# Expert-input hand-off of a pipelined attention and soft-tree FFN kernel: x_hi taken straight from PSUM, with the second layernorm's statistics, transposes and weight low-part splits rescheduled across engines

A Trainium2 kernel in raw Bass, reviewed for correctness before it was run.

## The reference

~~~python
import numpy as np
import jax
import jax.numpy as jnp
def _softmax(x, axis=-1):
    return jax.nn.softmax(x, axis=axis)
def _gelu(x):
    return jax.nn.gelu(x, approximate=True)
def _silu(x):
    return jax.nn.silu(x)
def _sigmoid(x):
    return jax.nn.sigmoid(x)
def _layernorm(x, axis=-1, eps=1e-05):
    m = jnp.mean(x, axis=axis, keepdims=True)
    v = jnp.var(x, axis=axis, keepdims=True)
    return (x - m) / jnp.sqrt(v + eps)
def _scatter_add(tgt, idx, src, axis=0):
    return tgt.at[idx].add(src)
def _segment_sum(src, seg, n):
    return jax.ops.segment_sum(src, seg, n)
kernel_name = 'mk_lm_tower_d1_tok_ids512_r4_4409b7'
def setup_inputs(seed: int=0):
    np.random.seed(seed)
    _w = jnp.asarray
    def _rec_inputs():
        import jax
        import jax.numpy as jnp
        _rk = jax.random.key(seed)
        x = jax.random.randint(jax.random.fold_in(_rk, 1), (16, 128), 0, 12564, jnp.int32)
        return x
    x = _rec_inputs()
    def _L0_tok_setup():
        import jax, jax.numpy as jnp
        import numpy as np
        VOCAB = 50257
        EMBED = 128
        key = jax.random.key(seed)
        k1, k2 = jax.random.split(key)
        x = jax.random.randint(k1, (8, 512), 0, VOCAB, dtype=jnp.int64 if jax.config.jax_enable_x64 else jnp.int32)
        w = jax.random.normal(k2, (VOCAB, EMBED), dtype=jnp.float32)
        return {'x': x, 'w': w}
    _L0_tok_all = _L0_tok_setup()
    _L0_tok_in = {k: v for k, v in _L0_tok_all.items() if k in ('w',)}
    del _L0_tok_all
    def _L0_attn_setup():
        import jax, jax.numpy as jnp
        import numpy as np
        B, N, IN_F, OUT_F, HEAD_D = (4, 1024, 128, 128, 64)
        THRESHOLD_LAMBDA_MIN = 0.001
        key = jax.random.key(seed)
        kx, kq, kk, kv = jax.random.split(key, 4)
        x = jax.random.normal(kx, (B, N, IN_F), dtype=jnp.float32)
        s = 1.0 / np.sqrt(IN_F)
        Wq = jax.random.uniform(kq, (HEAD_D, IN_F), dtype=jnp.float32, minval=-s, maxval=s)
        Wk = jax.random.uniform(kk, (HEAD_D, IN_F), dtype=jnp.float32, minval=-s, maxval=s)
        Wv = jax.random.uniform(kv, (OUT_F, IN_F), dtype=jnp.float32, minval=-s, maxval=s)
        log_lambda = jnp.zeros((1,), dtype=jnp.float32)
        return {'x': x, 'Wq': Wq, 'Wk': Wk, 'Wv': Wv, 'log_lambda': log_lambda}
    _L0_attn_all = _L0_attn_setup()
    _L0_attn_in = {k: v for k, v in _L0_attn_all.items() if k in ('Wq', 'Wk', 'Wv', 'log_lambda')}
    del _L0_attn_all
    def _L0_ffn_setup():
        import jax, jax.numpy as jnp
        import numpy as np
        DIM, DEPTH, MULT = (128, 3, 4)
        E = 2 ** DEPTH
        HID = MULT * DIM
        B, S = (4, 256)
        def _leaf_probs(flat_x, rw, rb):
            n_tok = flat_x.shape[0]
            leaf = jnp.ones((n_tok, 1), dtype=flat_x.dtype)
            for d in range(DEPTH):
                off, n = (2 ** d - 1, 2 ** d)
                logits = flat_x @ rw[off:off + n].T + rb[off:off + n]
                p = jax.nn.sigmoid(logits)
                leaf = (leaf[:, :, None] * jnp.stack([1.0 - p, p], axis=2)).reshape(n_tok, 2 * n)
            return leaf
        key = jax.random.key(seed)
        ks = jax.random.split(key, 7)
        sd = 1.0 / np.sqrt(DIM)
        sh = 1.0 / np.sqrt(HID)
        return {'x': jax.random.normal(ks[0], (B, S, DIM), dtype=jnp.float32), 'rw': jax.random.normal(ks[1], (E - 1, DIM), dtype=jnp.float32) * sd, 'rb': jax.random.normal(ks[2], (E - 1,), dtype=jnp.float32) * sd, 'w1': jax.random.normal(ks[3], (E, DIM, HID), dtype=jnp.float32) * sd, 'b1': jax.random.normal(ks[4], (E, HID), dtype=jnp.float32) * sd, 'w2': jax.random.normal(ks[5], (E, HID, DIM), dtype=jnp.float32) * sh, 'b2': jax.random.normal(ks[6], (E, DIM), dtype=jnp.float32) * sh}
    _L0_ffn_all = _L0_ffn_setup()
    _L0_ffn_in = {k: v for k, v in _L0_ffn_all.items() if k in ('rw', 'rb', 'w1', 'b1', 'w2', 'b2')}
    del _L0_ffn_all
    return {'x': x, 'L0_tok_w': _L0_tok_in['w'], 'L0_attn_Wq': _L0_attn_in['Wq'], 'L0_attn_Wk': _L0_attn_in['Wk'], 'L0_attn_Wv': _L0_attn_in['Wv'], 'L0_attn_log_lambda': _L0_attn_in['log_lambda'], 'L0_ffn_rw': _L0_ffn_in['rw'], 'L0_ffn_rb': _L0_ffn_in['rb'], 'L0_ffn_w1': _L0_ffn_in['w1'], 'L0_ffn_b1': _L0_ffn_in['b1'], 'L0_ffn_w2': _L0_ffn_in['w2'], 'L0_ffn_b2': _L0_ffn_in['b2']}
def reference(x, L0_tok_w, L0_attn_Wq, L0_attn_Wk, L0_attn_Wv, L0_attn_log_lambda, L0_ffn_rw, L0_ffn_rb, L0_ffn_w1, L0_ffn_b1, L0_ffn_w2, L0_ffn_b2):
    import jax
    import jax.numpy as jnp
    def _L0_tok_ref(x, w):
        import jax, jax.numpy as jnp
        import numpy as np
        VOCAB = 50257
        EMBED = 128
        return jnp.take(w, x, axis=0)
    def _L0_attn_ref(x, Wq, Wk, Wv, log_lambda):
        import jax, jax.numpy as jnp
        import numpy as np
        B, N, IN_F, OUT_F, HEAD_D = (4, 1024, 128, 128, 64)
        THRESHOLD_LAMBDA_MIN = 0.001
        Q = jnp.einsum('bni,di->bnd', x, Wq)
        K = jnp.einsum('bni,di->bnd', x, Wk)
        V = jnp.einsum('bni,oi->bno', x, Wv)
        q_sq = jnp.sum(Q * Q, axis=-1)
        k_sq = jnp.sum(K * K, axis=-1)
        cross = jnp.einsum('bnd,bmd->bnm', Q, K)
        dist_sq = jnp.maximum(q_sq[:, :, None] + k_sq[:, None, :] - 2.0 * cross, 0.0)
        lam = jnp.clip(jnp.exp(log_lambda[0]), THRESHOLD_LAMBDA_MIN, None)
        logits = -dist_sq / (2.0 * lam * lam)
        attn = jax.nn.softmax(logits, axis=-1)
        out = jnp.einsum('bnm,bmo->bno', attn, V)
        return out
    def _L0_ffn_ref(x, rw, rb, w1, b1, w2, b2):
        import jax, jax.numpy as jnp
        import numpy as np
        DIM, DEPTH, MULT = (128, 3, 4)
        E = 2 ** DEPTH
        HID = MULT * DIM
        B, S = (4, 256)
        def _leaf_probs(flat_x, rw, rb):
            n_tok = flat_x.shape[0]
            leaf = jnp.ones((n_tok, 1), dtype=flat_x.dtype)
            for d in range(DEPTH):
                off, n = (2 ** d - 1, 2 ** d)
                logits = flat_x @ rw[off:off + n].T + rb[off:off + n]
                p = jax.nn.sigmoid(logits)
                leaf = (leaf[:, :, None] * jnp.stack([1.0 - p, p], axis=2)).reshape(n_tok, 2 * n)
            return leaf
        b, s, dim = x.shape
        flat_x = x.reshape(b * s, dim)
        leaf_probs = _leaf_probs(flat_x, rw, rb)
        h = jnp.einsum('nd,edh->neh', flat_x, w1) + b1[None]
        h = jax.nn.gelu(h, approximate=False)
        y = jnp.einsum('neh,ehd->ned', h, w2) + b2[None]
        out = jnp.einsum('ned,ne->nd', y, leaf_probs)
        return out.reshape(b, s, dim)
    h = _L0_tok_ref(x, L0_tok_w)
    h = h + _L0_attn_ref(_layernorm(h, axis=-1), L0_attn_Wq, L0_attn_Wk, L0_attn_Wv, L0_attn_log_lambda)
    h = h + _L0_ffn_ref(_layernorm(h, axis=-1), L0_ffn_rw, L0_ffn_rb, L0_ffn_w1, L0_ffn_b1, L0_ffn_w2, L0_ffn_b2)
    return h
_drawn_inputs = setup_inputs
def setup_inputs(seed=0):
    import zlib
    import numpy as np
    out = dict(_drawn_inputs(seed))
    spreads = {}
    factors = {'L0_ffn_rb': 4.41, 'L0_ffn_b2': 3.03}
    for name, (base, spread) in spreads.items():
        noise = np.random.default_rng([zlib.crc32(name.encode()), seed]).standard_normal(out[name].shape)
        drawn = base * np.exp(spread * noise) if base else spread * noise
        out[name] = jnp.asarray(drawn.astype(out[name].dtype))
    for name, factor in factors.items():
        out[name] = (out[name] * factor).astype(out[name].dtype)
    return out
~~~

## The kernel before

This version passed the check below.

~~~python
import concourse.bass as bass
from concourse import mybir
from collections import namedtuple
from contextlib import ExitStack
def kernel_body(
    nc: bass.Bass,
    x: bass.AP,
    tok_w: bass.AP,
    wq: bass.AP,
    wk: bass.AP,
    wv: bass.AP,
    log_lambda: bass.AP,
    rw: bass.AP,
    rb: bass.AP,
    w1: bass.AP,
    b1: bass.AP,
    w2: bass.AP,
    b2: bass.AP,
    out: bass.AP,
):
    f32 = mybir.dt.float32
    f32r = mybir.dt.float32r
    i32 = mybir.dt.int32
    ALU = mybir.AluOpType
    ACT = mybir.ActivationFunctionType
    AX = mybir.AxisListType
    P = 128
    NB, S = x.shape
    D = tok_w.shape[1]
    HD = wq.shape[0]
    E, _, HID = w1.shape
    NODES = rw.shape[0]
    GB = 4
    G = NB // GB
    N = GB * S
    KT = HID // P
    UT = 2
    UPE = KT // UT
    U = E * UPE
    HS = 4
    AUG = HD + 2
    LN_EPS = 1e-5
    LAM_MIN = 0.001
    ROWS = NODES + E + E * KT
    assert S == P and D == P and N * 4 == 2048 and UPE == 2
    b1_rows = b1.rearrange("e (k p) -> (e k) p", p=P)
    w2_d = w2.rearrange("e (k p) d -> e p k d", p=P)
    out_d = out.rearrange("b p d -> p b d")
    leaf_d = nc.dram_tensor("leaf_scratch", (G, E, N), f32, kind="Internal").ap()
    ctx = ExitStack()
    with ctx:
        def sb(name, shape, dt=f32):
            return ctx.enter_context(nc.sbuf_tensor(name, shape, dt))
        def sem(name):
            return ctx.enter_context(nc.semaphore(name))
        ident = sb("ident", [P, P])
        ids_rows = sb("ids_rows", [32, S], i32)
        ids_cols = sb("ids_cols", [P, 32], i32)
        h = sb("h", [P, NB, D])
        wqk_rows = sb("wqk_rows", [P, D])
        wv_rows = sb("wv_rows", [P, D])
        small_rows = sb("small_rows", [P, D])
        wqkv_t = sb("wqkv_t", [P, 2 * HD + D])
        small_t = sb("small_t", [P, ROWS])
        rb_bc = sb("rb_bc", [P, NODES])
        lam = sb("lam", [P, 6])
        neg_half = sb("neg_half", [P, NB])
        w1_raw = sb("w1_raw", [P, E, HID])
        w2_raw = sb("w2_raw", [P, E, KT, D])
        w1_hi = sb("w1_hi", [P, E, HID], f32r)
        w1_lo = sb("w1_lo", [P, E, HID], f32r)
        w2_hi = sb("w2_hi", [P, E, KT, D], f32r)
        w2_lo = sb("w2_lo", [P, E, KT, D], f32r)
        stats = [sb("stats_attn", [P, NB, 6]), sb("stats_ffn", [P, GB, 6])]
        moment = [sb("moment_attn", [P, NB, 2]), sb("moment_ffn", [P, GB, 2])]
        veps = [sb("veps_attn", [P, NB]), sb("veps_ffn", [P, GB])]
        rstd = [sb("rstd_attn", [P, NB]), sb("rstd_ffn", [P, GB])]
        xn = sb("xn", [P, GB, D])
        xn_t = sb("xn_t", [P, N])
        qk = sb("qk", [P, GB, 2, AUG])
        v = sb("v", [P, GB, D + 1])
        sq = sb("sq", [P, GB, 2, HD])
        q_t = sb("q_t", [AUG, N])
        k_t = sb("k_t", [AUG, N])
        dmin = sb("dmin", [P, GB])
        dclip = sb("dclip", [P, GB])
        dist = sb("dist", [P, GB, S])
        prob = sb("prob", [P, GB, S])
        rinv = sb("rinv", [P, GB])
        prob_t = sb("prob_t", [P, N])
        x_t = sb("x_t", [P, N])
        x_hi = sb("x_hi", [P, N], f32r)
        x_lo = sb("x_lo", [P, N], f32r)
        z = sb("z", [P, GB, NODES])
        th = sb("th", [P, GB, NODES])
        side = sb("side", [P, GB, NODES, 2])
        leaf2 = sb("leaf2", [P, GB, 2, 2])
        leaf3 = sb("leaf3", [P, GB, 4, 2])
        leaf_t = sb("leaf_t", [E, N])
        leaf_bc = sb("leaf_bc", [P, E, N])
        g_full = sb("g_full", [P, 2, UT * N])
        g_hi = sb("g_hi", [P, HS, UT * N], f32r)
        g_lo = sb("g_lo", [P, HS, UT * N], f32r)
        acc = sb("acc", [P, N])
        part = sb("part", [P, 2, N])
        hid = [ctx.enter_context(nc.psum_tensor(f"hid{i}", [P, UT * N], f32)) for i in range(2)]
        y = [ctx.enter_context(nc.psum_tensor(f"y{i}", [P, N], f32)) for i in range(2)]
        pa = [ctx.enter_context(nc.psum_tensor(f"pa{i}", [P, N], f32)) for i in range(2)]
        ids_cleared = sem("ids_cleared")
        ids_in = sem("ids_in")
        ids_turned = sem("ids_turned")
        rows_in = sem("rows_in")
        lambda_in = sem("lambda_in")
        bias_in = sem("bias_in")
        weights_in = [sem(f"weights_in{e}") for e in range(E)]
        gathered = [sem("gathered_half0"), sem("gathered_half1")]
        gathered_rest = sem("gathered_rest")
        ident_zero = sem("ident_zero")
        ident_ready = sem("ident_ready")
        consts_set = sem("consts_set")
        rows_turned = sem("rows_turned")
        proj_ready = sem("proj_ready")
        small_ready = sem("small_ready")
        lam_exp = sem("lam_exp")
        lam_step = sem("lam_step")
        w_hi_done = sem("w_hi_done")
        w_lo_done = sem("w_lo_done")
        ln_stats = [sem("ln_stats_attn"), sem("ln_stats_ffn")]
        ln_moments = [sem("ln_moments_attn"), sem("ln_moments_ffn")]
        ln_var = [sem("ln_var_attn"), sem("ln_var_ffn")]
        ln_rstd = [sem("ln_rstd_attn"), sem("ln_rstd_ffn")]
        ln_done = [sem("ln_done_attn"), sem("ln_done_ffn")]
        xn_turned = sem("xn_turned")
        xn_t_ready = sem("xn_t_ready")
        qkv_done = sem("qkv_done")
        qk_ready = sem("qk_ready")
        v_ready = sem("v_ready")
        sq_done = sem("sq_done")
        norms_done = sem("norms_done")
        qk_turned = sem("qk_turned")
        q_t_ready = sem("q_t_ready")
        k_t_ready = sem("k_t_ready")
        cross_done = sem("cross_done")
        dmin_ready = sem("dmin_ready")
        dclip_ready = sem("dclip_ready")
        dist_ready = sem("dist_ready")
        prob_ready = sem("prob_ready")
        rinv_ready = sem("rinv_ready")
        prob_turned = sem("prob_turned")
        prob_t_ready = sem("prob_t_ready")
        pv_done = sem("pv_done")
        h_ready = sem("h_ready")
        x_turned = sem("x_turned")
        x_t_ready = sem("x_t_ready")
        x_hi_ready = sem("x_hi_ready")
        x_lo_ready = sem("x_lo_ready")
        router_done = sem("router_done")
        z_ready = sem("z_ready")
        th_ready = sem("th_ready")
        side_ready = sem("side_ready")
        leaf2_ready = sem("leaf2_ready")
        leaf3_ready = sem("leaf3_ready")
        leaf_turned = sem("leaf_turned")
        leaf_t_ready = sem("leaf_t_ready")
        leaf_stored = sem("leaf_stored")
        leaf_first = sem("leaf_first")
        leaf_second = sem("leaf_second")
        up_done = sem("up_done")
        gelu_done = sem("gelu_done")
        g_hi_act = sem("g_hi_act")
        g_hi_dve = sem("g_hi_dve")
        g_lo_done = sem("g_lo_done")
        down_done = sem("down_done")
        mixed = sem("mixed")
        added = sem("added")
        acc_turned = sem("acc_turned")
        out_ready = sem("out_ready")
        out_stored = sem("out_stored")
        rw_t = small_t[:, 0:NODES]
        def b2_t(e):
            return small_t[:, NODES + e:NODES + e + 1]
        def b1_t(e, k):
            c = NODES + E + e * KT + k
            return small_t[:, c:c + 1]
        neg_s = lam[:, 4:5]
        Chunk = namedtuple("Chunk", "group b0 nb banks turn")
        HALVES = [Chunk(0, i * GB // 2, GB // 2, bank, i + 1) for i, bank in enumerate((pa, y))]
        def whole(n):
            return Chunk(n, 0, GB, pa, n + len(HALVES))
        def last_turn(n):
            return n + len(HALVES)
        def tokens(c):
            return slice(c.b0 * S, (c.b0 + c.nb) * S)
        def attended(c, i):
            per_bank = c.nb // 2
            at = i % per_bank * (D + 1)
            return c.banks[i // per_bank][:, at:at + D + 1]
        def batch_rows(c):
            return slice(c.b0, c.b0 + c.nb)
        def rows(g):
            return h[:, bass.ds(g * GB, GB), :]
        def hi_on_act(u):
            return u not in (1, 6, 9, 10, 11, 15)
        def wait_high(engine, g, u):
            alike = [w for w in range(U) if hi_on_act(w) == hi_on_act(u)]
            engine.wait_ge(g_hi_act if hi_on_act(u) else g_hi_dve, g * len(alike) + alike.index(u) + 1)
        block = ctx.enter_context(nc.Block())
        @block.sync
        def _(sp):
            sp.wait_ge(ids_cleared, 1)
            sp.dma_start(ids_rows[0:NB, :], x).then_inc(ids_in, 16)
            sp.dma_start(wqk_rows[0:HD, :], wq).then_inc(rows_in, 16)
            sp.dma_start(wqk_rows[HD:2 * HD, :], wk).then_inc(rows_in, 16)
            sp.dma_start(wv_rows[:, :], wv).then_inc(rows_in, 16)
            sp.dma_start(small_rows[0:NODES, :], rw).then_inc(rows_in, 16)
            sp.dma_start(small_rows[NODES:NODES + E, :], b2).then_inc(rows_in, 16)
            sp.dma_start(small_rows[NODES + E:ROWS, :], b1_rows).then_inc(rows_in, 16)
            sp.dma_start(rb_bc[:, :], rb.rearrange("(a n) -> a n", a=1).to_broadcast([P, NODES])).then_inc(bias_in, 16)
            for i in range(2):
                sp.wait_ge(gathered[i], 16 * GB // 2)
            for e in range(E):
                sp.dma_start(w1_raw[:, e, :], w1[e, :, :]).then_inc(weights_in[e], 16)
                sp.dma_start(w2_raw[:, e, :, :], w2_d[e, :, :, :]).then_inc(weights_in[e], 16)
            def spread_leaves(n, first):
                sp.wait_ge(leaf_t_ready, n + 1)
                sp.dma_start(leaf_d[bass.ds(n, 1), :, :].rearrange("a e t -> (a e) t"),
                             leaf_t[:, :]).then_inc(leaf_stored, 16)
                sp.wait_ge(leaf_stored, 16 * n + 16)
                for part_of, (done, e0) in enumerate(((leaf_first, 0), (leaf_second, E // 2))):
                    if not first:
                        sp.wait_ge(mixed, (n - 1) * E + e0 + E // 2)
                    src = leaf_d[bass.ds(n, 1), e0:e0 + E // 2, :].rearrange("a e t -> a (e t)")
                    sp.dma_start(leaf_bc[:, e0:e0 + E // 2, :].rearrange("p e t -> p (e t)"),
                                 src.to_broadcast([P, (E // 2) * N])).then_inc(done, 16)
            def store(g):
                sp.wait_ge(out_ready, g + 1)
                sp.dma_start(out_d[:, bass.ds(g * GB, GB), :], rows(g)).then_inc(out_stored, 16)
            spread_leaves(0, True)
            with sp.Fori(0, G - 1) as g:
                spread_leaves(g + 1, False)
                store(g)
            store(G - 1)
            sp.wait_ge(out_stored, 16 * G)
        @block.gpsimd
        def _(pool):
            nc.gpsimd.memset(ident[:, :], 0.0).then_inc(ident_zero, 1)
            nc.gpsimd.memset(neg_half[:, :], -0.5).then_inc(consts_set, 1)
            pool.wait_ge(ident_zero, 1)
            nc.gpsimd.affine_select(out=ident[:, :], in_=ident[:, :], compare_op=ALU.not_equal, fill=1.0,
                                    base=0, pattern=[[-1, P]], channel_multiplier=1).then_inc(ident_ready, 1)
            def gather(b, done):
                nc.gpsimd.indirect_dma_start(
                    out=h[:, b, :], out_offset=None, in_=tok_w,
                    in_offset=bass.IndirectOffsetOnAxis(ap=ids_cols[:, b:b + 1], axis=0)).then_inc(done, 16)
            def inverse_deviation(k, turn, part):
                pool.wait_ge(ln_var[k], turn)
                nc.gpsimd.tensor_tensor(rstd[k][:, part], veps[k][:, part], neg_half[:, part],
                                        ALU.pow).then_inc(ln_rstd[k], 1)
            def weights_low(e):
                pool.wait_ge(w_hi_done, e + 1)
                nc.gpsimd.tensor_tensor(w1_lo[:, e, :], w1_raw[:, e, :], w1_hi[:, e, :].bitcast(f32), ALU.subtract)
                nc.gpsimd.tensor_tensor(w2_lo[:, e, :, :], w2_raw[:, e, :, :], w2_hi[:, e, :, :].bitcast(f32),
                                        ALU.subtract).then_inc(w_lo_done, 1)
            def add(g, e):
                pool.wait_ge(mixed, g * E + e + 1)
                if e > 1:
                    pool.wait_ge(added, g * (E - 1) + e - 1)
                nc.gpsimd.tensor_tensor(acc[:, :], acc[:, :], part[:, e % 2, :], ALU.add).then_inc(added, 1)
            pool.wait_ge(ids_turned, 1)
            pool.wait_ge(consts_set, 1)
            for c in HALVES:
                for b in range(c.b0, c.b0 + c.nb):
                    gather(b, gathered[c.turn - 1])
            gather(GB, gathered_rest)
            for c in HALVES:
                gather(GB + c.turn, gathered_rest)
                inverse_deviation(0, c.turn, batch_rows(c))
            for b in range(GB + 3, NB):
                gather(b, gathered_rest)
            for e in range(3):
                weights_low(e)
            for c in HALVES:
                inverse_deviation(1, c.turn, batch_rows(c))
            weights_low(3)
            inverse_deviation(0, len(HALVES) + 1, slice(GB, NB))
            for e in range(4, E):
                weights_low(e)
            def slots(g, n, ss, attention):
                for s in ss:
                    if attention and s == 10:
                        inverse_deviation(1, last_turn(n), slice(0, GB))
                    if s % 2 == 0 and s > 2:
                        add(g, s // 2 - 1)
            with pool.Fori(0, G - 1) as g:
                slots(g, g + 1, range(2, U), True)
                add(g, E - 1)
            slots(G - 1, G, range(2, U), False)
            add(G - 1, E - 1)
        @block.scalar
        def _(act):
            act.dma_start(lam[:, 0:1], log_lambda.rearrange("(a n) -> a n", a=1).to_broadcast([P, 1])).then_inc(lambda_in, 16)
            act.wait_ge(lambda_in, 16)
            nc.scalar.activation(lam[:, 1:2], lam[:, 0:1], ACT.Exp).then_inc(lam_exp, 1)
            def turned(c):
                act.wait_ge(xn_turned, c.turn)
                nc.scalar.activation(xn_t[:, tokens(c)], c.banks[0][:, 0:c.nb * S], ACT.Copy).then_inc(xn_t_ready, 1)
            def values(c):
                act.wait_ge(qkv_done, c.turn)
                nc.scalar.activation(v[:, batch_rows(c), 0:D], c.banks[1][:, 0:c.nb * D].rearrange("p (b d) -> p b d", b=c.nb),
                                     ACT.Copy).then_inc(v_ready, 1)
            def queries_keys(c):
                act.wait_ge(qkv_done, c.turn)
                nc.scalar.activation(qk[:, batch_rows(c), :, 0:HD],
                                     c.banks[0][:, 0:c.nb * 2 * HD].rearrange("p (b j c) -> p b j c", b=c.nb, j=2),
                                     ACT.Copy).then_inc(qk_ready, 1)
            def queries(c):
                act.wait_ge(qk_turned, c.turn)
                nc.scalar.activation(q_t[:, tokens(c)], c.banks[0][0:AUG, 0:c.nb * S], ACT.Copy).then_inc(q_t_ready, 1)
            def softmax(c):
                act.wait_ge(dist_ready, c.turn)
                nc.scalar.activation(prob[:, batch_rows(c), :], dist[:, batch_rows(c), :], ACT.Exp,
                                     scale=neg_s).then_inc(prob_ready, 1)
            def expert_input(c):
                act.wait_ge(x_turned, c.turn)
                nc.scalar.activation(x_t[:, tokens(c)], c.banks[1][:, 0:c.nb * S], ACT.Copy).then_inc(x_t_ready, 1)
            def input_high(c, first=False):
                act.wait_ge(x_t_ready, c.turn)
                if not first:
                    act.wait_ge(up_done, c.group * U * UT)
                nc.scalar.activation(x_hi[:, tokens(c)], x_t[:, tokens(c)], ACT.Copy).then_inc(x_hi_ready, 1)
            def weights_high(e):
                act.wait_ge(weights_in[e], 32)
                nc.scalar.activation(w1_hi[:, e, :], w1_raw[:, e, :], ACT.Copy)
                nc.scalar.activation(w2_hi[:, e, :, :], w2_raw[:, e, :, :], ACT.Copy).then_inc(w_hi_done, 1)
            def router_tanh(n):
                act.wait_ge(z_ready, n + 1)
                nc.scalar.activation(th[:, :, :], z[:, :, :], ACT.Tanh, scale=0.5).then_inc(th_ready, 1)
            def leaves_turned(n):
                act.wait_ge(leaf_turned, n + 1)
                nc.scalar.activation(leaf_t[:, :], pa[0][0:E, :], ACT.Copy).then_inc(leaf_t_ready, 1)
            def gelu(g, u, first=False):
                e, kp = u // UPE, u % UPE
                for t in range(UT):
                    act.wait_ge(up_done, (g * U + u) * UT + t + 1)
                    if t == 0 and (not first or u >= 2):
                        act.wait_ge(g_lo_done, g * U + u - 1)
                    last = nc.scalar.activation(g_full[:, u % 2, t * N:(t + 1) * N],
                                                hid[u % 2][:, t * N:(t + 1) * N], ACT.Gelu,
                                                bias=b1_t(e, kp * UT + t))
                last.then_inc(gelu_done, 1)
                if hi_on_act(u):
                    act.wait_ge(gelu_done, g * U + u + 1)
                    if not first or u >= HS:
                        act.wait_ge(down_done, g * U + u - HS + 1)
                    nc.scalar.activation(g_hi[:, u % HS, :], g_full[:, u % 2, :], ACT.Copy).then_inc(g_hi_act, 1)
            for stages, experts in (((turned,), (0, 1)), ((queries_keys, values), (2,)), ((queries,), (3,))):
                for c in HALVES:
                    for stage in stages:
                        stage(c)
                for e in experts:
                    weights_high(e)
            act.wait_ge(lam_step, 3)
            for c in HALVES:
                softmax(c)
            for e in (4, 5, 6):
                weights_high(e)
            for c in HALVES:
                expert_input(c)
                input_high(c, True)
            weights_high(7)
            gelu(0, 0, True)
            router_tanh(0)
            gelu(0, 1, True)
            leaves_turned(0)
            def slots(g, n, ss, attention, first):
                for s in ss:
                    c = whole(n) if attention else None
                    if attention and s == 4:
                        turned(c)
                    if attention and s == 6:
                        queries(c)
                    if attention and s == 12:
                        expert_input(c)
                    if attention and s == 13:
                        router_tanh(n)
                        input_high(c)
                    if s + 2 < U:
                        gelu(g, s + 2, first)
                    elif attention:
                        gelu(n, s + 2 - U)
                    if attention and s == 4:
                        queries_keys(c)
                        values(c)
                    if attention and s == 7:
                        softmax(c)
                    if attention and s == 14:
                        leaves_turned(n)
            slots(0, 1, range(0, 2), False, True)
            with act.Fori(0, G - 1) as g:
                slots(g, g + 1, range(2, U), True, False)
                slots(g + 1, g + 2, range(0, 2), False, False)
            slots(G - 1, G, range(2, U), False, False)
        @block.vector
        def _(dve):
            dve.memset(ids_rows[:, :], 0).then_inc(ids_cleared, 1)
            dve.memset(qk[:, :, 0, HD + 1:HD + 2], 1.0)
            dve.memset(qk[:, :, 1, HD:HD + 1], 1.0)
            dve.memset(v[:, :, D:D + 1], 1.0)
            dve.wait_ge(ids_in, 16)
            for j in range(S // 32):
                last = dve.transpose(ids_cols[32 * j:32 * j + 32, :], ids_rows[:, 32 * j:32 * j + 32])
            last.then_inc(ids_turned, 1)
            def moments(k, turn, b0, nb, row):
                for b in range(b0, b0 + nb):
                    last = dve.bn_stats(stats[k][:, b, :], row(b))
                last.then_inc(ln_stats[k], 1)
                dve.wait_ge(gathered[0], 16 * GB // 2)
                dve.wait_ge(ln_stats[k], turn)
                for b in range(b0, b0 + nb):
                    last = dve.bn_aggr(moment[k][:, b, :], stats[k][:, b, :])
                last.then_inc(ln_moments[k], 1)
                part = slice(b0, b0 + nb)
                dve.wait_ge(ln_moments[k], turn)
                dve.tensor_scalar(veps[k][:, part], moment[k][:, part, 1], LN_EPS, None, ALU.add).then_inc(ln_var[k], 1)
            def row_of(c, b):
                return h[:, bass.ds(c.group * GB + b, 1), :].rearrange("p a d -> p (a d)")
            def normalize(k, c):
                for b in range(c.b0, c.b0 + c.nb):
                    at = bass.ds(c.group * GB + b, 1) if k == 0 else slice(b, b + 1)
                    last = dve.tensor_scalar(xn[:, b, :], row_of(c, b), moment[k][:, at, 0], rstd[k][:, at],
                                             ALU.subtract, ALU.mult)
                last.then_inc(ln_done[k], 1)
            def norms(c):
                bs = batch_rows(c)
                dve.wait_ge(qk_ready, c.turn)
                for j, scale in ((0, 1.0), (1, 0.25)):
                    last = dve.scalar_tensor_tensor(out=sq[:, bs, j, :], in0=qk[:, bs, j, 0:HD], scalar=scale,
                                                    in1=qk[:, bs, j, 0:HD], op0=ALU.mult, op1=ALU.mult)
                last.then_inc(sq_done, 1)
                dve.wait_ge(sq_done, c.turn)
                for j in range(2):
                    last = dve.tensor_reduce(qk[:, bs, j, HD + j:HD + j + 1], sq[:, bs, j, :], AX.X, ALU.add)
                last.then_inc(norms_done, 1)
            def keys(c):
                dve.wait_ge(qk_turned, c.turn)
                dve.tensor_copy(k_t[:, tokens(c)], c.banks[1][0:AUG, 0:c.nb * S]).then_inc(k_t_ready, 1)
            def distances(c):
                bs = batch_rows(c)
                d = c.banks[0][:, 0:c.nb * S].rearrange("p (b m) -> p b m", b=c.nb)
                dve.wait_ge(cross_done, c.turn)
                dve.tensor_reduce(dmin[:, bs], d, AX.X, ALU.min).then_inc(dmin_ready, 1)
                dve.wait_ge(dmin_ready, c.turn)
                dve.tensor_scalar(dclip[:, bs], dmin[:, bs], 0.0, None, ALU.max).then_inc(dclip_ready, 1)
                dve.wait_ge(dclip_ready, c.turn)
                dve.scalar_tensor_tensor(out=dist[:, bs, :], in0=d, scalar=0.0,
                                         in1=dclip[:, bs].unsqueeze(2).to_broadcast([P, c.nb, S]),
                                         op0=ALU.max, op1=ALU.subtract).then_inc(dist_ready, 1)
            def probs_turned(c):
                dve.wait_ge(prob_turned, c.turn)
                dve.tensor_copy(prob_t[:, tokens(c)], c.banks[1][:, 0:c.nb * S]).then_inc(prob_t_ready, 1)
            def attend(c):
                dve.wait_ge(pv_done, c.turn)
                per_bank = c.nb // 2
                for j in range(2):
                    sums = c.banks[j][:, 0:per_bank * (D + 1)].rearrange("p (b d) -> p b d", b=per_bank)[:, :, D]
                    b = c.b0 + j * per_bank
                    last = dve.reciprocal(rinv[:, b:b + per_bank], sums)
                last.then_inc(rinv_ready, 1)
                dve.wait_ge(rinv_ready, c.turn)
                for i in range(c.nb):
                    b = c.b0 + i
                    last = dve.scalar_tensor_tensor(out=row_of(c, b), in0=attended(c, i)[:, 0:D],
                                                    scalar=rinv[:, b:b + 1], in1=row_of(c, b), op0=ALU.mult, op1=ALU.add)
                last.then_inc(h_ready, 1)
            def expert_moments(c):
                dve.wait_ge(gathered[0], 16 * GB // 2)
                dve.wait_ge(h_ready, c.turn)
                moments(1, c.turn, c.b0, c.nb, lambda b: row_of(c, b))
            def expert_normalize(c):
                dve.wait_ge(ln_rstd[1], c.turn)
                normalize(1, c)
            def input_low(c):
                dve.wait_ge(x_hi_ready, c.turn)
                dve.tensor_tensor(x_lo[:, tokens(c)], x_t[:, tokens(c)], x_hi[:, tokens(c)].bitcast(f32),
                                  ALU.subtract).then_inc(x_lo_ready, 1)
            def router_bias(n):
                dve.wait_ge(router_done, n + 1)
                src = pa[0][:, 0:GB * 8].rearrange("p (b c) -> p b c", b=GB)[:, :, 0:NODES]
                dve.tensor_tensor(z[:, :, :], src, rb_bc[:, :].unsqueeze(1).to_broadcast([P, GB, NODES]),
                                  ALU.add).then_inc(z_ready, 1)
            def leaves(n):
                dve.wait_ge(th_ready, n + 1)
                dve.tensor_scalar(side[:, :, :, 0], th[:, :, :], -0.5, 0.5, ALU.mult, ALU.add)
                dve.tensor_scalar(side[:, :, :, 1], th[:, :, :], 0.5, 0.5, ALU.mult, ALU.add).then_inc(side_ready, 1)
                dve.wait_ge(side_ready, n + 1)
                dve.tensor_tensor(leaf2[:, :, :, :], side[:, :, 0, :].unsqueeze(3).to_broadcast([P, GB, 2, 2]),
                                  side[:, :, 1:3, :], ALU.mult).then_inc(leaf2_ready, 1)
                dve.wait_ge(leaf2_ready, n + 1)
                dve.tensor_tensor(leaf3[:, :, :, :],
                                  leaf2[:, :, :, :].rearrange("p b i j -> p b (i j)").unsqueeze(3).to_broadcast([P, GB, 4, 2]),
                                  side[:, :, 3:7, :], ALU.mult).then_inc(leaf3_ready, 1)
            def split(g, u, first=False):
                if not hi_on_act(u):
                    dve.wait_ge(gelu_done, g * U + u + 1)
                    if not first or u >= HS:
                        dve.wait_ge(down_done, g * U + u - HS + 1)
                    dve.tensor_copy(g_hi[:, u % HS, :], g_full[:, u % 2, :]).then_inc(g_hi_dve, 1)
                wait_high(dve, g, u)
                dve.tensor_tensor(g_lo[:, u % HS, :], g_full[:, u % 2, :], g_hi[:, u % HS, :].bitcast(f32),
                                  ALU.subtract).then_inc(g_lo_done, 1)
            def mix(g, e):
                dve.wait_ge(down_done, g * U + UPE * (e + 1))
                if e == 0:
                    dve.wait_ge(leaf_first, 16 * g + 16)
                if e == E // 2:
                    dve.wait_ge(leaf_second, 16 * g + 16)
                if e > 2:
                    dve.wait_ge(added, g * (E - 1) + e - 2)
                dst = acc[:, :] if e == 0 else part[:, e % 2, :]
                dve.scalar_tensor_tensor(out=dst, in0=y[e % 2][:, :], scalar=b2_t(e), in1=leaf_bc[:, e, :],
                                         op0=ALU.add, op1=ALU.mult).then_inc(mixed, 1)
            def finish(g):
                dve.wait_ge(acc_turned, g + 1)
                dve.tensor_tensor(rows(g), pa[1][:, :].rearrange("p (b d) -> p b d", b=GB), rows(g),
                                  ALU.add).then_inc(out_ready, 1)
            dve.wait_ge(rows_turned, 1)
            wt = pa[0][:, 0:2 * HD + D]
            dve.tensor_copy(wqkv_t[:, 0:HD], wt[:, 0:HD])
            dve.tensor_scalar(wqkv_t[:, HD:2 * HD], wt[:, HD:2 * HD], -2.0, None, ALU.mult)
            dve.tensor_copy(wqkv_t[:, 2 * HD:], wt[:, 2 * HD:]).then_inc(proj_ready, 1)
            dve.tensor_copy(small_t[:, :], pa[0][:, 2 * P:2 * P + ROWS]).then_inc(small_ready, 1)
            dve.wait_ge(lam_exp, 1)
            dve.tensor_scalar(lam[:, 2:3], lam[:, 1:2], LAM_MIN, 2.0 ** 0.5, ALU.max, ALU.mult).then_inc(lam_step, 1)
            dve.wait_ge(lam_step, 1)
            dve.tensor_tensor(lam[:, 3:4], lam[:, 2:3], lam[:, 2:3], ALU.mult).then_inc(lam_step, 1)
            dve.wait_ge(lam_step, 2)
            dve.reciprocal(lam[:, 5:6], lam[:, 3:4]).then_inc(consts_set, 1)
            dve.wait_ge(consts_set, 2)
            dve.tensor_scalar(lam[:, 4:5], lam[:, 5:6], -1.0, None, ALU.mult).then_inc(lam_step, 1)
            def attention_moments(c):
                dve.wait_ge(gathered[c.turn - 1], 16 * c.nb)
                moments(0, c.turn, c.b0, c.nb, lambda b: h[:, b, :])
            def attention_normalize(c):
                dve.wait_ge(ln_rstd[0], c.turn)
                normalize(0, c)
            for stage in (attention_moments, attention_normalize, norms, keys, distances):
                for c in HALVES:
                    stage(c)
            for stage in (probs_turned, attend, expert_moments, expert_normalize, input_low):
                for c in HALVES:
                    stage(c)
            dve.wait_ge(gathered_rest, 16 * (NB - GB))
            moments(0, len(HALVES) + 1, GB, NB - GB, lambda b: h[:, b, :])
            dve.wait_ge(bias_in, 16)
            router_bias(0)
            split(0, 0, True)
            leaves(0)
            split(0, 1, True)
            def slots(g, n, ss, attention, first):
                for s in ss:
                    c = whole(n) if attention else None
                    if attention and s == 2:
                        dve.wait_ge(ln_rstd[0], len(HALVES) + 1)
                        normalize(0, c)
                    if s % 2 == 0 and s > 0:
                        mix(g, s // 2 - 1)
                    if s == 0 and not first:
                        mix(g - 1, E - 1)
                    if attention:
                        if s == 5:
                            norms(c)
                        if s == 6:
                            keys(c)
                        if s == 7:
                            distances(c)
                        if s == 8:
                            probs_turned(c)
                        if s == 10:
                            expert_moments(c)
                        if s == 11:
                            expert_normalize(c)
                        if s == 13:
                            router_bias(n)
                            leaves(n)
                            input_low(c)
                    if s == 1 and not first:
                        finish(g - 1)
                    if attention and s == 9:
                        attend(c)
                    if s + 2 < U:
                        split(g, s + 2, first)
                    elif attention:
                        split(n, s + 2 - U)
            slots(0, 1, range(0, 2), False, True)
            with dve.Fori(0, G - 1) as g:
                slots(g, g + 1, range(2, U), True, False)
                slots(g + 1, g + 2, range(0, 2), False, False)
            slots(G - 1, G, range(2, U), False, False)
            mix(G - 1, E - 1)
            finish(G - 1)
        @block.tensor
        def _(pe):
            mm, turn = nc.tensor.matmul, nc.tensor.transpose
            pe.wait_ge(ident_ready, 1)
            pe.wait_ge(rows_in, 16 * 6)
            turn(pa[0][:, 0:P], wqk_rows[:, :], ident[:, :])
            turn(pa[0][:, P:2 * P], wv_rows[:, :], ident[:, :])
            turn(pa[0][:, 2 * P:2 * P + ROWS], small_rows[0:ROWS, :], ident[0:ROWS, 0:ROWS]).then_inc(rows_turned, 1)
            def norm_turn(k, c):
                pe.wait_ge(ln_done[k], c.turn)
                for i in range(c.nb):
                    last = turn(c.banks[k][:, i * P:(i + 1) * P], xn[:, c.b0 + i, :], ident[:, :])
                last.then_inc((xn_turned, x_turned)[k], 1)
            def project(c):
                pe.wait_ge(xn_t_ready, c.turn)
                for i in range(c.nb):
                    x_b, at = xn_t[:, (c.b0 + i) * P:(c.b0 + i + 1) * P], slice(i * P, (i + 1) * P)
                    mm(c.banks[0][:, at], x_b, wqkv_t[:, 0:2 * HD], start=True, stop=True)
                    last = mm(c.banks[1][:, at], x_b, wqkv_t[:, 2 * HD:], start=True, stop=True)
                last.then_inc(qkv_done, 1)
            def qk_turn(c):
                pe.wait_ge(v_ready, c.turn)
                pe.wait_ge(norms_done, c.turn)
                for j in range(2):
                    for i in range(c.nb):
                        last = turn(c.banks[j][0:AUG, i * P:(i + 1) * P], qk[:, c.b0 + i, j, :], ident[:, :])
                last.then_inc(qk_turned, 1)
            def distances(c):
                pe.wait_ge(q_t_ready, c.turn)
                pe.wait_ge(k_t_ready, c.turn)
                for i in range(c.nb):
                    tok = slice((c.b0 + i) * P, (c.b0 + i + 1) * P)
                    last = mm(c.banks[0][:, i * P:(i + 1) * P], q_t[:, tok], k_t[:, tok], start=True, stop=True)
                last.then_inc(cross_done, 1)
            def probs_turn(c):
                pe.wait_ge(prob_ready, c.turn)
                for i in range(c.nb):
                    last = turn(c.banks[1][:, i * P:(i + 1) * P], prob[:, c.b0 + i, :], ident[:, :])
                last.then_inc(prob_turned, 1)
            def attend(c):
                pe.wait_ge(prob_t_ready, c.turn)
                for i in range(c.nb):
                    b = c.b0 + i
                    last = mm(attended(c, i), prob_t[:, b * P:(b + 1) * P], v[:, b, :], start=True, stop=True)
                last.then_inc(pv_done, 1)
            def router(n):
                pe.wait_ge(x_t_ready, last_turn(n))
                for b in range(GB):
                    last = mm(pa[0][:, 8 * b:8 * b + NODES], x_t[:, b * P:(b + 1) * P], rw_t, start=True, stop=True)
                last.then_inc(router_done, 1)
            def leaf_turn(n):
                pe.wait_ge(leaf3_ready, n + 1)
                for b in range(GB):
                    last = turn(pa[0][0:E, b * P:(b + 1) * P], leaf3[:, b, :, :].rearrange("p i j -> p (i j)"), ident[:, :])
                last.then_inc(leaf_turned, 1)
            def up(g, u, first=False):
                e, kp = u // UPE, u % UPE
                if kp == 0:
                    pe.wait_ge(w_hi_done, e + 1)
                    pe.wait_ge(w_lo_done, e + 1)
                if u == 0:
                    pe.wait_ge(x_hi_ready, last_turn(g))
                if not first or u >= 2:
                    pe.wait_ge(gelu_done, g * U + u - 1)
                for t in range(UT):
                    k = kp * UT + t
                    dst = hid[u % 2][:, t * N:(t + 1) * N]
                    w_hi, w_lo = w1_hi[:, e, k * P:(k + 1) * P], w1_lo[:, e, k * P:(k + 1) * P]
                    mm(dst, w_hi, x_hi[:, :], start=True, stop=False)
                    mm(dst, w_lo, x_hi[:, :], start=False, stop=False)
                    if u == 0 and t == 0:
                        pe.wait_ge(x_lo_ready, last_turn(g))
                    mm(dst, w_hi, x_lo[:, :], start=False, stop=True).then_inc(up_done, 1)
            def down(g, u, first=False):
                e, kp = u // UPE, u % UPE
                dst = y[e % 2][:, :]
                wait_high(pe, g, u)
                if kp == 0 and e != 1 and (not first or e >= 2):
                    pe.wait_ge(mixed, g * E + e - 1)
                for t in range(UT):
                    k = kp * UT + t
                    mm(dst, w2_hi[:, e, k, :], g_hi[:, u % HS, t * N:(t + 1) * N], start=k == 0, stop=False)
                    mm(dst, w2_lo[:, e, k, :], g_hi[:, u % HS, t * N:(t + 1) * N], start=False, stop=False)
                pe.wait_ge(g_lo_done, g * U + u + 1)
                for t in range(UT):
                    k = kp * UT + t
                    last = mm(dst, w2_hi[:, e, k, :], g_lo[:, u % HS, t * N:(t + 1) * N], start=False, stop=k == KT - 1)
                last.then_inc(down_done, 1)
            def sum_turn(g):
                pe.wait_ge(added, (g + 1) * (E - 1))
                for b in range(GB):
                    last = turn(pa[1][:, b * P:(b + 1) * P], acc[:, b * P:(b + 1) * P], ident[:, :])
                last.then_inc(acc_turned, 1)
            pe.wait_ge(small_ready, 1)
            for c in HALVES:
                norm_turn(0, c)
            pe.wait_ge(proj_ready, 1)
            for stage in (project, qk_turn, distances, probs_turn, attend):
                for c in HALVES:
                    stage(c)
            for c in HALVES:
                norm_turn(1, c)
            up(0, 0, True)
            router(0)
            up(0, 1, True)
            leaf_turn(0)
            def slots(g, n, ss, attention, first):
                for s in ss:
                    if s + 2 < U:
                        up(g, s + 2, first)
                    elif attention:
                        up(n, s + 2 - U)
                    c = whole(n) if attention else None
                    if attention:
                        if s == 4:
                            project(c)
                        if s == 9:
                            attend(c)
                    if s == 1 and not first:
                        sum_turn(g - 1)
                    down(g, s, first)
                    if attention:
                        if s == 3:
                            norm_turn(0, c)
                        if s == 5:
                            qk_turn(c)
                        if s == 6:
                            distances(c)
                        if s == 8:
                            probs_turn(c)
                        if s == 11:
                            norm_turn(1, c)
                        if s == 12:
                            router(n)
                        if s == 13:
                            leaf_turn(n)
            slots(0, 1, range(0, 2), False, True)
            with pe.Fori(0, G - 1) as g:
                slots(g, g + 1, range(2, U), True, False)
                slots(g + 1, g + 2, range(0, 2), False, False)
            slots(G - 1, G, range(2, U), False, False)
            sum_turn(G - 1)
_INS = ['x', 'L0_tok_w', 'L0_attn_Wq', 'L0_attn_Wk', 'L0_attn_Wv', 'L0_attn_log_lambda',
        'L0_ffn_rw', 'L0_ffn_rb', 'L0_ffn_w1', 'L0_ffn_b1', 'L0_ffn_w2', 'L0_ffn_b2']
_OUTS = [((16, 128, 128), 'float32')]
def kernel(**inputs):
    import numpy as _np
    import concourse.bacc as _bacc
    from concourse import mybir as _mybir
    from concourse.bass_utils import run_bass_kernel_spmd as _run
    nc = _bacc.Bacc("TRN2", target_bir_lowering=False, num_devices=1)
    arrays, args = {}, []
    for name in _INS:
        a = _np.ascontiguousarray(inputs[name])
        arrays[f"in_{name}_dram"] = a
        args.append(nc.dram_tensor(f"in_{name}_dram", a.shape, _mybir.dt.from_np(a.dtype), kind="ExternalInput").ap())
    for i, (shape, dtype) in enumerate(_OUTS):
        dt = _mybir.dt.from_np(_np.dtype(dtype))
        args.append(nc.dram_tensor(f"out_{i}_dram", shape, dt, kind="ExternalOutput").ap())
    kernel_body(nc, *args)
    r = _run(nc, [arrays], core_ids=[0])
    got = tuple(r.results[0][f"out_{i}_dram"] for i in range(len(_OUTS)))
    return got[0]
~~~

## The change

The change shortens the path from the second layernorm to the expert matmuls. ScalarE now rounds x_hi directly from the transposed PSUM bank instead of from the SBUF copy x_t, and in the prologue it does so before making x_t. VectorE takes the FFN statistics one slot earlier, and TensorE issues the layernorm transposes ahead of down(g, 12). GpSimd computes the prologue's inverse deviations for the second layernorm before `weights_low(2)`, so that up(0, 0) can start sooner.

~~~diff
--- before.py
+++ after.py
@@ -276,19 +276,20 @@
                 gather(GB + c.turn, gathered_rest)
                 inverse_deviation(0, c.turn, batch_rows(c))
             for b in range(GB + 3, NB):
                 gather(b, gathered_rest)
-            for e in range(3):
+            for e in range(2):
                 weights_low(e)
             for c in HALVES:
                 inverse_deviation(1, c.turn, batch_rows(c))
-            weights_low(3)
+            for e in (2, 3):
+                weights_low(e)
             inverse_deviation(0, len(HALVES) + 1, slice(GB, NB))
             for e in range(4, E):
                 weights_low(e)
             def slots(g, n, ss, attention):
                 for s in ss:
-                    if attention and s == 10:
+                    if attention and s == 9:
                         inverse_deviation(1, last_turn(n), slice(0, GB))
                     if s % 2 == 0 and s > 2:
                         add(g, s // 2 - 1)
             with pool.Fori(0, G - 1) as g:
@@ -323,12 +324,12 @@
             def expert_input(c):
                 act.wait_ge(x_turned, c.turn)
                 nc.scalar.activation(x_t[:, tokens(c)], c.banks[1][:, 0:c.nb * S], ACT.Copy).then_inc(x_t_ready, 1)
             def input_high(c, first=False):
-                act.wait_ge(x_t_ready, c.turn)
+                act.wait_ge(x_turned, c.turn)
                 if not first:
                     act.wait_ge(up_done, c.group * U * UT)
-                nc.scalar.activation(x_hi[:, tokens(c)], x_t[:, tokens(c)], ACT.Copy).then_inc(x_hi_ready, 1)
+                nc.scalar.activation(x_hi[:, tokens(c)], c.banks[1][:, 0:c.nb * S], ACT.Copy).then_inc(x_hi_ready, 1)
             def weights_high(e):
                 act.wait_ge(weights_in[e], 32)
                 nc.scalar.activation(w1_hi[:, e, :], w1_raw[:, e, :], ACT.Copy)
                 nc.scalar.activation(w2_hi[:, e, :, :], w2_raw[:, e, :, :], ACT.Copy).then_inc(w_hi_done, 1)
@@ -364,10 +365,11 @@
                 softmax(c)
             for e in (4, 5, 6):
                 weights_high(e)
             for c in HALVES:
+                input_high(c, True)
+            for c in HALVES:
                 expert_input(c)
-                input_high(c, True)
             weights_high(7)
             gelu(0, 0, True)
             router_tanh(0)
             gelu(0, 1, True)
@@ -480,8 +482,9 @@
                 dve.wait_ge(ln_rstd[1], c.turn)
                 normalize(1, c)
             def input_low(c):
                 dve.wait_ge(x_hi_ready, c.turn)
+                dve.wait_ge(x_t_ready, c.turn)
                 dve.tensor_tensor(x_lo[:, tokens(c)], x_t[:, tokens(c)], x_hi[:, tokens(c)].bitcast(f32),
                                   ALU.subtract).then_inc(x_lo_ready, 1)
             def router_bias(n):
                 dve.wait_ge(router_done, n + 1)
@@ -574,10 +577,8 @@
                         if s == 7:
                             distances(c)
                         if s == 8:
                             probs_turned(c)
-                        if s == 10:
-                            expert_moments(c)
                         if s == 11:
                             expert_normalize(c)
                         if s == 13:
                             router_bias(n)
@@ -590,8 +591,10 @@
                     if s + 2 < U:
                         split(g, s + 2, first)
                     elif attention:
                         split(n, s + 2 - U)
+                    if attention and s == 9:
+                        expert_moments(c)
             slots(0, 1, range(0, 2), False, True)
             with dve.Fori(0, G - 1) as g:
                 slots(g, g + 1, range(2, U), True, False)
                 slots(g + 1, g + 2, range(0, 2), False, False)
@@ -715,8 +718,10 @@
                         if s == 4:
                             project(c)
                         if s == 9:
                             attend(c)
+                        if s == 12:
+                            norm_turn(1, c)
                     if s == 1 and not first:
                         sum_turn(g - 1)
                     down(g, s, first)
                     if attention:
@@ -727,10 +732,8 @@
                         if s == 6:
                             distances(c)
                         if s == 8:
                             probs_turn(c)
-                        if s == 11:
-                            norm_turn(1, c)
                         if s == 12:
                             router(n)
                         if s == 13:
                             leaf_turn(n)
~~~

## The check

The check is the build for the chip, then a run in the instruction-level simulator with its race detector on. The run must end, and the outputs must be finite and agree with the reference within bounds. The ways it can end:

A. it passes
B. a data race: two accesses to the same memory (SBUF, PSUM or DRAM) that nothing orders, a PSUM bank conflict among them
C. a semaphore race: a wait that different increments can meet, or an increment or clear that is not ordered with a wait and can change what the wait sees
D. deadlock or hang: instructions wait on each other for ever, whether the build finds the cycle, the simulator stops, or the run times out
E. NaN or inf turns up in an output or on the way
F. wrong values: finite, but they differ from the reference by more than the check allows
G. a read of memory that was never written or still holds another tile's data, or an access out of bounds
H. the build refuses the kernel: no space, an operand or instruction that the hardware rules do not allow, or a check of the builder such as low-precision accumulation
I. the chip stops the program with an error

## The review, before the run

**PSUM lifetime of `c.banks[1]` (most at risk).** `input_high` now reads the bank that `norm_turn(1, c)` wrote, so the bank must live until `x_hi` is written.
- RAW: `act.wait_ge(x_turned, c.turn)` covers the write, since the increment sits on the last transpose.
- WAR in the loop: ACT reads `pa[1]` at s=12 (`expert_input`) and s=13 (`input_high`). After `norm_turn(1)`, PE writes only `pa[0]` (`router`, `leaf_turn`), `y` and `hid` until `sum_turn(g)` in slot 1 of the next group. Before that, `up(n, 0)` at s=14 runs `pe.wait_ge(x_hi_ready, last_turn(g))`, called with g=n. That orders both ACT reads.
- WAR in the prologue: the halves use `pa[1]` and `y[1]`. `y[1]` is next written by `down(0, 2)`, and `pa[1]` by `project` at s=4. PE has by then waited for `x_hi_ready` ≥ 2 in `up(0, 0)` and `x_t_ready` ≥ 2 in `router(0)`.
- Collisions: the Trainium skill's PSUM page makes any two engines in one bank and quadrant an error, reads included. Of the two `pa` banks, DVE reads only `pa[0]` (`router_bias`) while ACT reads `pa[1]`. DVE `attend` precedes `ln_done[1]`, and `finish` waits for `acc_turned`.

**x_t and x_hi in SBUF.**
- In the prologue `x_hi_ready` no longer implies x_t. `input_low` reads both and gained `dve.wait_ge(x_t_ready, c.turn)`. `router` already had its own wait.
- x_hi overwrite in the loop: `up_done ≥ n*32` retires PE's reads. DVE's earlier `input_low` is ordered through `ln_done[1]`, PE and `x_turned`.
- x_t overwrite: the same chain covers `input_low`, and PE program order covers the earlier `router`.

**Moved statistics.** `expert_moments` now follows `split(g, 11)` at s=9. `attend(c)` comes earlier in that slot, and the `h_ready` wait remains. Each step keeps its own semaphore, which matters because the VectorE page says the pipeline drain does not make a same-engine read safe. The previous group's Pool read of `veps[1]` was closed by `ln_rstd[1]`. The rewrite of `rstd[1]` is behind the new `ln_var[1]`, which follows the old normalize.

**Pool order.** In the loop, s=9 still lies between `add(g, 3)` at s=8 and `add(g, 4)` at s=10, exactly where the s=10 call ran before. In the prologue `w_lo_done` still counts 0..7 in expert order. Inverse deviations need only `ln_var[1]` = 1 and 2, and nothing producing those waits for `weights_low(2)`.

**Deadlock around slots 9 to 13.**
- PE s=12 runs `up(g, 14)`, `norm_turn(1)`, `down(g, 12)`, `router`. `up(g, 14)` needs `gelu(g, 12)`, which is ACT s=10.
- `norm_turn` needs DVE s=11. That needs `split(g, 12)`, whose ACT high copy needs `down(g, 8)`. It also needs `mix(g, 4)`, which needs `down(g, 9)` and `add(g, 2)`. All are issued earlier on PE and Pool.
- ACT `expert_input` at s=12 waits for `x_turned`; the transposes need nothing from ACT s=12.
- `input_high` waits for `up(g, 15)`, issued at PE s=13 before `leaf_turn`; that needs `gelu(g, 13)`, ACT s=11. There is no cycle.
- Prologue: both `norm_turn(1)` calls precede `up(0, 0)`, so ACT can finish both `input_high` calls before `expert_input`.

**xn reuse.** PE reads xn at s=12. DVE overwrites it at s=2 of the next trip, after waiting for `router_done`, which follows those reads on PE.

**Numerics and build.** x_t was an exact fp32 copy of the bank, so x_hi rounds the same values and x_lo still subtracts from x_t. Shapes match: 256 columns per half, 512 for the whole group. ScalarE may read fp32 PSUM, and the f32r SBUF output is unchanged.

**Least trusted place:** the second, later read of `pa[1]` at ACT s=13, since PE's release of that bank now rests on `x_hi_ready` at s=14. It holds.

Chances: A 93%, B 3%, C 0.5%, D 1.5%, E 0.3%, F 0.7%, G 0.3%, H 0.5%, I 0.2%.

Forecast: A

## The result

The version passed the check.

## Which parts matter

Each of these was run through the same check:

- the change without its part at lines 280 to 280 (from `for e in range(3):`) of the kernel before: failed with a data race ("RaceCondition: Single-core race (core 0) / WRITE(w1_lo) without proper synchronization with prior op WRITE(w1_lo) which is Pool instruction #31, but this WRITE is only synchronized with Pool instructions through #17. / Prior Instruction I-206 :  PL TensorTensor wait:S[w_hi_done]>=3 out=[dt.float32r@w1_lo_set+1024:[[4096, 128], [1, 512]]] in=[dt.float32@w1_raw_set+1024:[[4096, 128], [1, 512]], dt.float32@w1_hi_set+1024:[[4096, 128], [1, 512]]] op=AluOpType.subtract ")
- the change without its part at lines 327 to 369 (from `act.wait_ge(x_t_ready, c.turn)`) of the kernel before: passed the check
- the change without its part at lines 484 to 484 (from `dve.tensor_tensor(x_lo[:, tokens(c)], x_t[:, tokens(c)], x_hi[:, token`) of the kernel before: read memory that it had not written, or went out of bounds ("RuntimeError: Attempt to read data for sbuf tensor x_t (id: 45) accessed memory that's uninitialized")

## Why

**x_t against x_hi in the prologue.** ScalarE now runs `input_high(c, True)` for both halves before `expert_input` for either. `x_hi_ready` therefore rises for each half before that half's x_t is written.

VectorE's `input_low` subtracts x_hi from x_t, so it needs both tensors. The added line `dve.wait_ge(x_t_ready, c.turn)` supplies the missing order. The run without that line decides this: it stopped with "Attempt to read data for sbuf tensor x_t (id: 45) accessed memory that's uninitialized".

Before the change one wait was enough, because `input_high` itself waited for `x_t_ready`. In the loop, ScalarE still issues `expert_input` at s=12 ahead of `input_high` at s=13. What a missing wait would do there was not run.

**The PSUM bank read twice.** `c.banks[1]` now has two ScalarE readers, and both wait for `x_turned`.
- In the prologue the later reader is `expert_input`. PE passes `pe.wait_ge(x_t_ready, last_turn(n))` in `router(0)` before `down(0, 2)` rewrites `y[1]` and before `project` rewrites `pa[1]`.
- In the loop the later reader is `input_high`. PE passes `pe.wait_ge(x_hi_ready, last_turn(g))` in `up(n, 0)` at s=14, and `sum_turn` rewrites `pa[1]` only in slot 1 of the next group.

The run without the part at lines 327 to 369 kept the read from x_t and the old prologue order, and passed. The switch to PSUM is therefore not needed for correct results. That part as a whole, the PSUM read together with the new prologue order, is what makes the extra VectorE wait necessary, since without it `x_hi_ready` again implies x_t.

**Weight low parts.** Two loops must together name each of the experts 0 to 3 once: `for e in range(2):` and `for e in (2, 3):`. With the first left at `range(3)`, `weights_low(2)` is issued twice.

That run failed on two unordered writes of w1_lo. The message gives `wait:S[w_hi_done]>=3` and offset 1024, which is 2 × 512 and so expert 2. A second harm would follow: the extra increment would make `w_lo_done` reach 4 before `weights_low(3)`, and `pe.wait_ge(w_lo_done, e + 1)` could pass early for expert 3. The run ended before showing that, so it is not run.

**The moved norm_turn.** PE s=12 now issues `up(g, 14)`, `norm_turn(1, c)`, `down(g, 12)`, `router(n)`. `norm_turn` waits for VectorE's `expert_normalize` at s=11. That follows `split(g, 12)`, whose ScalarE copy needs `down(g, 8)`, and `mix(g, 4)`, which needs `down(g, 9)`. All were issued earlier.

A slip would be to place `norm_turn` after `router(n)`. PE would then wait in `router` for `x_t_ready`, ScalarE would wait for `x_turned`, and the transposes that raise it would stand behind PE's own wait. This is not run.

**Moved statistics and Pool.** `expert_moments` goes from after `mix(g, 4)` to just before it, still behind `attend` and its `h_ready` wait. The Pool move from s=10 to s=9 leaves the instruction order unchanged: the call already preceded `add(g, 4)` and still follows `add(g, 3)`.

**Not settled.** No run takes out the move of `expert_moments`, of `norm_turn` or of the loop's Pool call; every run of the changed kernel shown here has all three. No run measures whether any part saves time.

## On a chip

The pass leaves the speed gain open: no timing is shown, and ScalarE now reads the bank a second time. The PSUM page says that two engines in one bank and quadrant at once raise an error, and the semaphores in the code keep them apart. Whether the chip rounds the f32r copies and evaluates Gelu as the simulator does rests on nothing shown.

## The review in hindsight

The forecast was right. A step that the runs bear out was "In the prologue `x_hi_ready` no longer implies x_t. `input_low` reads both and gained `dve.wait_ge(x_t_ready, c.turn)`." The run without that wait failed on x_t, which confirms both the need and the reason.

The check that `w_lo_done` "still counts 0..7 in expert order" covered the other load-bearing part. The run with expert 2 issued twice broke exactly that.

The place named as least trusted, the second read of `pa[1]`, was traced to a real ordering line. None of the runs tests that line by removal; the variant that drops the PSUM read also passes. The review closed the new slot order on PE by walking the main waits back to earlier instructions, and the passing run agrees.

## What to carry to other kernels

When a producer is reordered so that one result no longer depends on another, list every consumer that used a single semaphore as proof of both, and give it a wait for each; the run without the `x_t_ready` wait failed on exactly this. When work is split over two loops, check that their ranges together name each item once: an overlap in one of the runs gave two unordered writes of the same slice. When a PSUM bank gains a second reader on the same engine, find which reader is last on each path and check that the next writer waits for that one. If the readers are on different engines, check that the writer is ordered after both and, where the two reads share a quadrant, that they are ordered too, since the chip does not arbitrate collisions and a read against a read counts as one.
